# A change to a kernel

A Trainium2 kernel in raw Bass. Each change is traced through the code before it is run; then its result is given, and at the end why.

## The inputs

From the reference program:

~~~python
kernel_name = 'mk_perceiver_d1_seqx_r2_20d557'
~~~

The reference program's inputs, by name, type and shape:

~~~text
x: float32 [128, 32, 512]
ctx_1024: float32 [128, 257, 512]
mask_BxSxS2_ik0: int32 [128, 32, 257]
L0_xattn_Wq: float32 [512, 512]
L0_xattn_bq: float32 [512]
L0_xattn_Wk: float32 [512, 512]
L0_xattn_bk: float32 [512]
L0_xattn_Wv: float32 [512, 512]
L0_xattn_bv: float32 [512]
L0_xattn_Wo: float32 [512, 512]
L0_xattn_bo: float32 [512]
L0_attn_Wqkv: float32 [1536, 512]
L0_attn_Wout: float32 [512, 512]
L0_ffn_W: float32 [8, 512, 512]
L0_ffn_b: float32 [8, 512]
L0_ffn_logits: float32 [8]
L0_ffn_u: float32 [8]
~~~

## The kernel

This version passes the check below. Parts that the changes do not touch are left out, as marked.

~~~python
# ... lines 1 to 3 stand in the diff
F32 = mybir.dt.float32
F32R = mybir.dt.float32r
I32 = mybir.dt.int32
U32 = mybir.dt.uint32
ALU = mybir.AluOpType
ACT = mybir.ActivationFunctionType
AX = mybir.AxisListType
P = 128
B, S, D, H = 128, 32, 512, 16
DK = D // H
KEYS = 257
NK = KEYS - 1
C = D // P
HG = P // DK
TOK = B * S
SUP = 512
NSUP = TOK // SUP
TILES = SUP // P
PAIRS = B // 2
QUADS = B // 4
OPS = 8
SCALE = float(DK) ** -0.5
EPS = 1e-5
MASKED = -1e30
FAR = 3.0e38
def wait(eng, sem, value):
    if not (isinstance(value, int) and value <= 0):
        eng.wait_ge(sem, value)
def product3(eng, out, w_hi, w_lo, m_hi, m_lo):
    last = None
    for c in range(C):
# ... lines 35 to 70 stand in the diff
            return ctx.enter_context(nc.sbuf_tensor("a_" + name, shape, dt))
        def sem(name):
            return ctx.enter_context(nc.semaphore("a_" + name))
        raw = sb("raw", [P, 4, C, D])
        wq_hi = sb("wq_hi", [P, C, D], F32R)
        wq_lo = sb("wq_lo", [P, C, D], F32R)
        last_t = sb("last_t", [P, C, B])
        bq = sb("bq", [P, C])
# ... lines 79 to 91 stand in the diff
        PROJ, TRN, VL = (0, 1), (2, 3), 4
        weights_in = [sem(f"weights_in{k}") for k in range(4)]
        consts_in, last_in, pick_in = sem("consts_in"), sem("last_in"), sem("pick_in")
        pick_act, pick_dve = sem("pick_act"), sem("pick_dve")
        x_in = [sem("x_in0"), sem("x_in1")]
# ... lines 97 to 103 stand in the diff
        q_mm, q_evac = sem("q_mm"), sem("q_evac")
        q_stored = sem("q_stored")
        block = ctx.enter_context(nc.Block())
        hi = (wq_hi, w["wk_hi"], w["wv_hi"], w["wo_hi"])
        lo = (wq_lo, w["wk_lo"], w["wv_lo"], w["wo_lo"])
        @block.sync
        def _(sp):
            def load(s, par):
                wait(sp, transposed, 4 * (s - 1))
                sp.dma_start(x[:, par], io["x"][s].rearrange("t p n -> p t n")).then_inc(x_in[par], 16)
            def store(s):
                sp.wait_ge(q_evac, s * 4 + 4)
                sp.dma_start(scr["q"][s].rearrange("a p n -> p a n"),
                             q[:].rearrange("p a g t -> p a (g t)")).then_inc(q_stored, 16)
# ... lines 118 to 124 left out
            for k in (2, 1, 3):
                sp.dma_start(raw[:, k], io[names[k]]).then_inc(weights_in[k], 16)
            sp.dma_start(last_t[:], io["ctx_last"]).then_inc(last_in, 16)
# ... lines 128 to 142 stand in the diff
            step(0, 0)
# ... lines 144 to 148 left out
            step(NSUP - 2, 0, norm=False)
# ... lines 150 to 157 stand in the diff
                    wait(act, q_mm, (s - 1) * 4)
                act.copy(xt_hi[:, par, c, :], ps[:, TRN[c % 2], :]).then_inc(xt_hi_done, 1)
            def weight(k):
# ... lines 161 to 168 stand in the diff
                        wait(act, q_stored, s * 16)
                    act.activation(q[:, :, g, :], ps[:, PROJ[g % 2], :].rearrange("p (a t) -> p a t", t=64),
                                   ACT.Identity, bias=bqs[:, g:g + 1], scale=SCALE).then_inc(q_evac, 1)
                    if turn:
                        for c in CHUNKS_AFTER[g]:
                            high(s + 1, 1 - par, c)
                if isinstance(s, int) and s < 2:
                    weight((2, 1)[s])
            def select():
# ... lines 178 to 181 left out
                act.activation(pick[:, 1, :], pick[:, 6, :], ACT.Ln, scale=-1.0).then_inc(pick_act, 1)
                act.wait_ge(pick_dve, 2)
                act.activation(pick[:, 4, :], pick[:, 0, :], ACT.Exp, bias=pick[:, 3, 0:1],
# ... lines 185 to 203 stand in the diff
                    dve.tensor_tensor(xt_lo[:, par, c, :], ps[:, TRN[c % 2], :], xt_hi[:, par, c, :].bitcast(F32),
                                      ALU.subtract).then_inc(xt_lo_done, 1)
            def split_low(k, n):
                dve.wait_ge(hi_done, n)
                dve.tensor_tensor(lo[k][:], raw[:, k], hi[k][:].bitcast(F32), ALU.subtract).then_inc(lo_done, 1)
            def step(s, par, norm=True, turn=True):
                if norm:
                    ln(s + 2, par, s // 2 + 2 if isinstance(s, int) else nth[0])
                if turn:
                    lows(s + 1, 1 - par)
                if isinstance(s, int) and s < 2:
                    split_low((2, 1)[s], s + 2)
# ... lines 216 to 244 left out
            with dve.Fori(1, NSUP // 2 - 1) as i:
                nth[0] = i + 2
                step(i * 2, 0)
# ... lines 248 to 253 stand in the diff
                if c == 0:
                    pe.wait_ge(xn_done, s + 1)
                wait(pe, xt_lo_done, s * 4 + (c - 1))
# ... lines 257 to 260 left out
            def step(s, par, norm=True, turn=True):
                pe.wait_ge(xt_lo_done, s * 4 + 4)
                for g in range(C):
                    wait(pe, q_evac, s * 4 + (g - 1))
                    product3(pe, ps[:, PROJ[g % 2], :],
                             lambda c: wq_hi[:, c, g * P:(g + 1) * P], lambda c: wq_lo[:, c, g * P:(g + 1) * P],
                             lambda c: xt_hi[:, par, c, :], lambda c: xt_lo[:, par, c, :]).then_inc(q_mm, 1)
                    if turn:
                        for c in CHUNKS_AFTER[g]:
                            turn_chunk(s + 1, 1 - par, c)
# ... lines 271 to 284 left out
        def _(pool):
            pool.memset(w["ident"][:], 0.0).then_inc(w["ident_ready"], 1)
            pool.wait_ge(w["ident_ready"], 1)
            pool.affine_select(out=w["ident"][:], in_=w["ident"][:], compare_op=ALU.not_equal, fill=1.0,
                               base=0, pattern=[[-1, P]], channel_multiplier=1).then_inc(w["ident_ready"], 1)
def phase_b(nc, io, w, scr):
    with ExitStack() as ctx:
        def sb(name, shape, dt=F32):
# ... lines 293 to 304 stand in the diff
        qb_hi = sb("qb_hi", [P, 2, C, P], F32R)
        qb_lo = sb("qb_lo", [P, 2, C, P], F32R)
        sm = sb("sm", [P, 2, C, KEYS])
        pr = sb("pr", [P, 2, C, KEYS])
# ... lines 309 to 312 left out
        ot = sb("ot", [P, C, P])
        ot_hi = sb("ot_hi", [P, C, P], F32R)
        ot_lo = sb("ot_lo", [P, C, P], F32R)
# ... lines 316 to 332 stand in the diff
        inv_done, norm_done = sem("inv_done"), sem("norm_done")
        pt_mm, pt_evac = sem("pt_mm"), sem("pt_evac")
        pv_mm, o_done = sem("pv_mm"), sem("o_done")
        ot_hi_done, ot_done = sem("ot_hi_done"), sem("ot_done")
        op_mm, xb_done, x2_done, x2_stored = sem("op_mm"), sem("xb_done"), sem("x2_done"), sem("x2_stored")
# ... lines 338 to 341 left out
        FIRST, LAST = 1, PAIRS // 2 - 1
        @block.sync
# ... lines 344 to 366 stand in the diff
            quad_io(0)
            with sp.Fori(FIRST, LAST - 1) as i:
# ... lines 369 to 372 left out
                quad_io(i)
# ... lines 374 to 381 stand in the diff
            def expand(p, par, h, nth):
                if h == 0:
                    pool.wait_ge(q_in[par], nth * 16)
                wait(pool, sc_mm, (p * 2 + (h - 1)) * 4)
# ... lines 386 to 410 left out
        def _(act):
            def step(p, par, attend=True, project=True, ahead=True):
                def evac(n):
                    if not project:
                        return
                    act.wait_ge(proj_mm, p * 8 + (n + 1))
                    if n < 4:
                        if n == 0:
                            wait(act, sc_mm, (p - 1) * 8)
                        act.activation(kt_hi[:, par, n, :, 0:NK], ps[:, PROJ[n % 2], :].rearrange(
                            "p (h k) -> p h k", h=2), ACT.Identity, bias=w["bk"][:, n:n + 1]).then_inc(k_hi_done, 1)
                    else:
                        if n == 4:
                            wait(act, pv_mm, (p - 1) * 2)
                        act.copy(v[:, par, n - 4, :], ps[:, PROJ[n % 2], :]).then_inc(v_done, 1)
# ... lines 426 to 448 left out
                evac(4)
                evac(5)
# ... lines 451 to 456 stand in the diff
            with act.Fori(FIRST, LAST) as i:
# ... lines 458 to 462 left out
        def _(dve):
            def split(p, par, h):
# ... lines 465 to 481 stand in the diff
            def step(p, par, attend=True, project=True, ahead=True):
# ... lines 483 to 503 left out
                def norm(h):
                    if not attend:
                        return
                    b = (p - 1) * 2 + h
                    dve.wait_ge(exp_done, b * 4 + 4)
                    dve.reciprocal(rinv[:, h, :], rsum[:, h, :]).then_inc(inv_done, 1)
                    dve.wait_ge(inv_done, b + 1)
                    for g in range(C):
                        i = dve.tensor_scalar(pr[:, h, g, 0:NK], pr[:, h, g, 0:NK], rinv[:, h, g:g + 1], None,
                                              ALU.mult)
                    i.then_inc(norm_done, 1)
# ... lines 515 to 523 left out
                def quad_out():
                    k = p // 2 - 1 if isinstance(p, int) else loop[0]
                    dve.wait_ge(o_done, k * 4 + 4)
                    wait(dve, op_mm, k)
# ... lines 528 to 533 stand in the diff
                    wait(dve, x2_stored, k * 16)
                    dve.wait_ge(op_mm, k + 1)
                    dve.tensor_tensor(x2[:], ps[:, OUT, :], x[:], ALU.add).then_inc(x2_done, 1)
# ... lines 537 to 545 left out
                if ahead:
                    split(p + 1, 1 - par, 0)
                norm(1)
# ... lines 549 to 554 stand in the diff
            bk_cols = w["bk"][:].unsqueeze(2).unsqueeze(3).to_broadcast([P, C, 2, 2])
            for par in range(2):
                dve.tensor_copy(kt_hi[:, par, :, :, NK:], bk_cols).then_inc(bk_ready, 1)
            dve.wait_ge(bk_ready, 2)
            for par in range(2):
# ... lines 560 to 567 stand in the diff
            with dve.Fori(FIRST, LAST) as i:
# ... lines 569 to 574 left out
        def _(pe):
            def step(p, par, attend=True, project=True, ahead=True):
# ... lines 577 to 656 left out
                project_block(7)
# ... lines 658 to 665 stand in the diff
                loop[0] = i
# ... lines 667 to 670 left out
def phase_c(nc, io, w, scr):
    with ExitStack() as ctx:
        def sb(name, shape, dt=F32):
# ... lines 674 to 718 stand in the diff
        TURN3 = 7
        LAG = 3
        def steps(eng, step):
# ... lines 722 to 725 left out
            step(NSUP - 1, more=False)
        @block.sync
# ... lines 728 to 761 stand in the diff
                               pattern=[[1, P]], channel_multiplier=-1).then_inc(consts, 1)
            pool.wait_ge(consts, 3)
            blocks = causal[:].rearrange("p (b q) -> p b q", q=S)
            pool.affine_select(out=blocks, in_=blocks, compare_op=ALU.is_ge, fill=0.0, base=0,
                               pattern=[[-S, P // S], [0, S]], channel_multiplier=1).then_inc(consts, 1)
            pool.wait_ge(consts, 4)
# ... lines 768 to 783 stand in the diff
        def _(act):
            def high(s, c, mm, hi_sem, hi, free, count):
# ... lines 786 to 789 left out
            def step(s, prev=True, more=True):
                def evac(n):
                    act.wait_ge(qkv_mm, s * 12 + (n + 1))
                    bank = ps[:, PROJ[n % 2], :]
# ... lines 794 to 799 stand in the diff
                                               bank[r].rearrange("p (t q) -> p t q", q=P), ACT.Copy, scale=SCALE)
                    elif n < 8:
                        i = act.copy(k[:, n - 4, :], bank)
# ... lines 803 to 861 stand in the diff
                                  ALU.subtract).then_inc(lo_sem, 1)
            def ffn_add(s, t):
                if t == 0:
                    dve.wait_ge(xb_done, s + 1)
# ... lines 866 to 885 stand in the diff
                for t in range(TILES):
                    if prev:
# ... lines 888 to 923 stand in the diff
                low(NSUP - 1, c, t3_hi, t3_lo, xt3_hi, xt3_lo)
            for t in range(TILES):
                ffn_add(NSUP - 1, t)
        @block.tensor
        def _(pe):
# ... lines 929 to 937 left out
            def tile_product(s, t, x_hi, x_lo, n, mm, done, before, count):
# ... lines 939 to 943 left out
                product3(pe, ps[:, PROJ[t % 2], :], lambda c: x_hi[:, c, r], lambda c: x_lo[:, c, r],
                         lambda c: w_hi[n][:, c, :], lambda c: w_lo[n][:, c, :]).then_inc(mm, 1)
# ... lines 946 to 951 stand in the diff
                        wait(pe, x3_done, s * 4 + (n - 1))
                    out = ps[:, PROJ[n % 2], :]
# ... lines 954 to 971 left out
                def values(n):
# ... lines 973 to 979 stand in the diff
                        r = slice(j * DK, (j + 1) * DK)
# ... lines 981 to 983 left out
                    for j in range(HG):
                        r = slice(j * DK, (j + 1) * DK)
                        m = pr[:, g, j * P:(j + 1) * P]
# ... lines 987 to 1011 stand in the diff
            pe.wait_ge(t3_lo, NSUP * 4)
            for t in range(TILES):
                tile_product(NSUP - 1, t, xt3_hi, xt3_lo, 4, ffn_mm, y_done, x3_done, NSUP * 4)
def program(nc, io):
    scr_q = nc.dram_tensor("q_scratch", [PAIRS, P, C * 64], F32, kind="Internal").ap()
    scr_x2 = nc.dram_tensor("x2_scratch", [QUADS, P, D], F32, kind="Internal").ap()
    scr = {
        "q": scr_q.rearrange("(s a) p n -> s a p n", s=NSUP),
        "q_pairs": scr_q.rearrange("a p (g t) -> a p g t", g=C),
        "x2": scr_x2,
# ... lines 1022 to 1037 stand in the diff
            phase_b(nc, io, w, scr)
        phase_c(nc, io, w, scr)
def kernel(**inputs):
# ... lines 1041 to 1044 left out
    ctx = a["ctx_1024"]
# ... lines 1046 to 1065 left out
    io = dict(t)
# ... lines 1067 to 1073 left out
        io[n] = t[n].rearrange("(c p) n -> p c n", p=P)
# ... lines 1075 to 1077 left out
~~~

## The check

Each version is built for the chip and then run in the instruction-level simulator with its race detector on. The run must end, and the outputs must be finite and agree with the reference within bounds. A version can fail by a data race, a semaphore race, a deadlock, NaN or inf, wrong values, a read of memory that it has not written, or a refusal by the build. The simulator fills memory that was never written with NaN and refuses most reads of bytes that still belong to an earlier tile.

## Change 1, to the kernel above

~~~diff
--- before.py
+++ after.py
@@ -1,3 +1,4 @@
+import math
 from contextlib import ExitStack
 import concourse.bass as bass
 from concourse import mybir
@@ -35,36 +36,60 @@
         for k, (w, m) in enumerate(((w_hi, m_hi), (w_hi, m_lo), (w_lo, m_hi))):
             last = eng.matmul(out, w(c), m(c), start=(c == 0 and k == 0), stop=(c == C - 1 and k == 2))
     return last
-def normalise(dve, x, xn, stats, mv, small, gate, var_ready, seed_ready, done, step_sem, base, n):
+def normalise(dve, x, xn, w, done, step_sem, base):
+    stats, mv, small = w["stats"], w["mv"], w["small"]
+    v, y, t2 = small[:, 0, :], small[:, 1, :], small[:, 2, :]
     for t in range(TILES):
         i = dve.bn_stats(stats[:, t, :], x[:, t, :])
     i.then_inc(step_sem, 1)
     dve.wait_ge(step_sem, base + 1)
-    dve.memset(gate, 0.0)
+    dve.memset(w["gate"][:], 0.0)
     for t in range(TILES):
         i = dve.bn_aggr(mv[:, t, :], stats[:, t, :])
     i.then_inc(step_sem, 1)
     dve.wait_ge(step_sem, base + 2)
-    dve.tensor_scalar(small[:, 0, :], mv[:, :, 1], EPS, None, ALU.add).then_inc(var_ready, 1)
-    dve.wait_ge(seed_ready, n + 1)
-    dve.tensor_tensor(small[:, 2, :], small[:, 1, :], small[:, 1, :], ALU.mult).then_inc(step_sem, 1)
+    dve.tensor_scalar(v, mv[:, :, 1], EPS, None, ALU.add).then_inc(step_sem, 1)
     dve.wait_ge(step_sem, base + 3)
-    dve.tensor_tensor(small[:, 2, :], small[:, 2, :], small[:, 0, :], ALU.mult).then_inc(step_sem, 1)
-    dve.wait_ge(step_sem, base + 4)
-    dve.tensor_scalar(small[:, 2, :], small[:, 2, :], -0.5, 1.5, ALU.mult, ALU.add).then_inc(step_sem, 1)
-    dve.wait_ge(step_sem, base + 5)
-    dve.tensor_tensor(small[:, 1, :], small[:, 1, :], small[:, 2, :], ALU.mult).then_inc(step_sem, 1)
-    dve.wait_ge(step_sem, base + 6)
+    dve.tensor_scalar(y.bitcast(I32), v.bitcast(I32), -0.5, MAGIC, ALU.mult, ALU.add).then_inc(step_sem, 1)
+    for k in range(NEWTON):
+        dve.wait_ge(step_sem, base + (4 + 3 * k))
+        dve.scalar_tensor_tensor(t2, v, -0.5, y, ALU.mult, ALU.mult).then_inc(step_sem, 1)
+        dve.wait_ge(step_sem, base + (5 + 3 * k))
+        dve.tensor_tensor(t2, t2, y, ALU.mult).then_inc(step_sem, 1)
+        dve.wait_ge(step_sem, base + (6 + 3 * k))
+        dve.scalar_tensor_tensor(y, t2, 1.5, y, ALU.add, ALU.mult).then_inc(step_sem, 1)
+    dve.wait_ge(step_sem, base + LN_STEPS)
     for t in range(TILES):
         i = dve.tensor_scalar(xn[:, t, :], x[:, t, :], mv[:, t, 0:1], small[:, 1, t:t + 1],
                               ALU.subtract, ALU.mult)
     i.then_inc(done, 1)
-LN_STEPS = 6
-def rsqrt_seed(act, small, var_ready, half_sem, seed_ready, n):
-    act.wait_ge(var_ready, n + 1)
-    act.activation(small[:, 3, :], small[:, 0, :], ACT.Ln).then_inc(half_sem, 1)
-    act.wait_ge(half_sem, n + 1)
-    act.activation(small[:, 1, :], small[:, 3, :], ACT.Exp, scale=-0.5).then_inc(seed_ready, 1)
+MAGIC = 1597463007.0
+NEWTON = 3
+LN_STEPS = 4 + 3 * NEWTON
+def split_context(dve, w, p, par, h):
+    raw = w["ctx"][:, par, h]
+    keys = slice(h * NK, (h + 1) * NK)
+    for c in range(C):
+        i = dve.tensor_scalar(w["split_hi"][:, par, c, keys], raw[:, c, 0:NK], raw[:, c, NK:KEYS],
+                              None, ALU.subtract)
+    i.then_inc(w["cx_hi_done"], 1)
+    dve.wait_ge(w["cx_hi_done"], p * 2 + (h + 1))
+    for c in range(C):
+        i = dve.scalar_tensor_tensor(w["split_lo"][:, par, c, keys], raw[:, c, 0:NK], raw[:, c, NK:KEYS],
+                                     w["split_hi"][:, par, c, keys].bitcast(F32), ALU.subtract, ALU.subtract)
+    i.then_inc(w["cx_done"], 1)
+def load_context(sp, io, w, p, par):
+    for h in range(2):
+        sp.dma_start(w["ctx"][:, par, h], io["ctx"][p * 2 + h]).then_inc(w["ctx_in"][par], 16)
+def self_weight_high(act, w, n):
+    act.wait_ge(w["w_in"][n], 16)
+    act.copy(w["c_hi"][n].rearrange("p c n -> p (c n)"),
+             w["staging"][n].rearrange("p c n -> p (c n)")).then_inc(w["w_hi_done"], 1)
+def self_weight_low(dve, w, n):
+    dve.wait_ge(w["w_hi_done"], n + 1)
+    dve.tensor_tensor(w["c_lo"][n].rearrange("p c n -> p (c n)"), w["staging"][n].rearrange("p c n -> p (c n)"),
+                      w["c_hi"][n].bitcast(F32).rearrange("p c n -> p (c n)"),
+                      ALU.subtract).then_inc(w["w_lo_done"], 1)
 def phase_a(nc, io, w, scr):
     with ExitStack() as ctx:
         def sb(name, shape, dt=F32):
@@ -79,13 +104,8 @@
         bqs = sb("bqs", [P, C])
         bv = sb("bv", [P, C])
         x = sb("x", [P, 2, TILES, D])
-        xt_hi = sb("xt_hi", [P, 2, C, SUP], F32R)
-        xt_lo = sb("xt_lo", [P, 2, C, SUP], F32R)
+        xt_hi, xt_lo = w["split_hi"], w["split_lo"]
         q = sb("q", [P, SUP // 64, C, 64])
-        stats = sb("stats", [P, TILES, 6])
-        mv = sb("mv", [P, TILES, 2])
-        small = sb("small", [P, 4, TILES])
-        gate = sb("gate", [1, 1])
         pick = sb("pick", [1, 8, OPS])
         best = sb("best", [1, OPS])
         ps = ctx.enter_context(nc.psum_tensor("a_ps", [P, 8, 512], F32))
@@ -97,7 +117,6 @@
         hi_done, lo_done = sem("hi_done"), sem("lo_done")
         bqs_done = sem("bqs_done")
         vl_mm, vl_done = sem("vl_mm"), sem("vl_done")
-        var_ready, half, seed_ready = sem("var_ready"), sem("half"), sem("seed_ready")
         step_sem, xn_done = sem("ln_step"), sem("xn_done")
         transposed = sem("transposed")
         xt_hi_done, xt_lo_done = sem("xt_hi_done"), sem("xt_lo_done")
@@ -128,15 +147,20 @@
             sp.dma_start(pick[:, 0, :], io["logits"]).then_inc(pick_in, 16)
             sp.dma_start(pick[:, 1, :], io["u"]).then_inc(pick_in, 16)
             load(2, 0)
+            load(3, 1)
             store(0)
-            load(3, 1)
+            load(4, 0)
             store(1)
-            with sp.Fori(1, NSUP // 2 - 1) as i:
-                for par in range(2):
-                    load(i * 2 + (2 + par), par)
-                    store(i * 2 + par)
-            store(NSUP - 2)
-            store(NSUP - 1)
+            with sp.Fori(1, NSUP // 2 - 2) as i:
+                load(i * 2 + 3, 1)
+                store(i * 2)
+                load(i * 2 + 4, 0)
+                store(i * 2 + 1)
+            load(NSUP - 1, 1)
+            load_context(sp, io, w, 0, 0)
+            load_context(sp, io, w, 1, 1)
+            for s in range(NSUP - 4, NSUP):
+                store(s)
             sp.wait_ge(q_stored, 16 * NSUP)
         CHUNKS_AFTER = ((0, 1), (2,), (3,), ())
         def steps(eng, step, before_last):
@@ -150,8 +174,6 @@
             step(NSUP - 1, 1, norm=False, turn=False)
         @block.scalar
         def _(act):
-            def seed(s):
-                rsqrt_seed(act, small, var_ready, half, seed_ready, s)
             def high(s, par, c):
                 act.wait_ge(transposed, s * 4 + (c + 1))
                 if c == 0:
@@ -161,8 +183,6 @@
                 act.wait_ge(weights_in[k], 16)
                 act.copy(hi[k][:], raw[:, k]).then_inc(hi_done, 1)
             def step(s, par, norm=True, turn=True):
-                if norm:
-                    seed(s + 2)
                 for g in range(C):
                     act.wait_ge(q_mm, s * 4 + (g + 1))
                     if g == 0:
@@ -185,19 +205,16 @@
                                accum_out=pick[:, 5, 0:1]).then_inc(pick_act, 1)
                 act.wait_ge(pick_act, 3)
                 act.activation(pick[:, 6, 0:1], pick[:, 5, 0:1], ACT.Ln).then_inc(pick_act, 1)
-            seed(0)
             weight(0)
             for c in range(C):
                 high(0, 0, c)
-            seed(1)
             act.wait_ge(bqs_done, 1)
             steps(act, step, select)
         @block.vector
         def _(dve):
             def ln(s, par, nth):
                 dve.wait_ge(x_in[par], nth * 16)
-                normalise(dve, x[:, par], x[:, par], stats, mv, small, gate[:], var_ready, seed_ready,
-                          xn_done, step_sem, s * LN_STEPS, s)
+                normalise(dve, x[:, par], x[:, par], w, xn_done, step_sem, s * LN_STEPS)
             def lows(s, par):
                 for c in range(C):
                     dve.wait_ge(xt_hi_done, s * 4 + (c + 1))
@@ -248,6 +265,10 @@
                 step(i * 2 + 1, 1)
             select()
             step(NSUP - 2, 0, norm=False)
+            dve.wait_ge(q_mm, (NSUP - 1) * 4)
+            dve.wait_ge(w["ctx_in"][0], 32)
+            split_context(dve, w, 0, 0, 0)
+            split_context(dve, w, 0, 0, 1)
         @block.tensor
         def _(pe):
             def turn_chunk(s, par, c):
@@ -293,12 +314,10 @@
             return ctx.enter_context(nc.sbuf_tensor("b_" + name, shape, dt))
         def sem(name):
             return ctx.enter_context(nc.semaphore("b_" + name))
-        raw = sb("raw", [P, 2, 2, C, KEYS])
-        cx_hi = sb("cx_hi", [P, 2, C, 2 * NK], F32R)
-        cx_lo = sb("cx_lo", [P, 2, C, 2 * NK], F32R)
+        cx_hi, cx_lo = w["split_hi"], w["split_lo"]
         kt_hi = sb("kt_hi", [P, 2, C, 2, KEYS + 1], F32R)
         kt_lo = sb("kt_lo", [P, 2, C, 2, KEYS + 1], F32R)
-        v = sb("v", [P, 2, 4, D])
+        v = w["v"]
         mask_raw = sb("mask_raw", [P, 2, KEYS], I32)
         mask = sb("mask", [P, 2, 2, KEYS])
         qt = sb("qt", [P, 2, C, 64])
@@ -316,17 +335,16 @@
         x = sb("x", [P, D])
         x2 = sb("x2", [P, D])
         bo = sb("bo", [P, D])
-        gate = sb("gate", [1, 2 * C])
+        gate = sb("gates", [1, 2 * C])
         one = sb("one", [P, 1])
         ps = ctx.enter_context(nc.psum_tensor("b_ps", [P, 8, 512], F32))
         PROJ, SC, PT, OUT = (0, 1), (2, 3, 4), (5, 6), 7
-        ctx_in = [sem("ctx_in0"), sem("ctx_in1")]
         q_in = [sem("q_in0"), sem("q_in1")]
         mask_in, x_in, bo_in = sem("mask_in"), sem("x_in"), sem("bo_in")
         zeroed, bk_ready = sem("zeroed"), sem("bk_ready")
         qb_hi_done = sem("qb_hi_done")
         mask_ready, qb_ready = sem("mask_ready"), sem("qb_ready")
-        cx_hi_done, cx_done = sem("cx_hi_done"), sem("cx_done")
+        ctx_in, cx_done = w["ctx_in"], w["cx_done"]
         proj_mm = sem("proj_mm")
         k_hi_done, k_done, v_done = sem("k_hi_done"), sem("k_done"), sem("v_done")
         sc_mm, masked, exp_done = sem("sc_mm"), sem("masked"), sem("exp_done")
@@ -344,23 +362,24 @@
         def _(sp):
             def load_ctx(p, par):
                 wait(sp, cx_done, (p - 1) * 2)
-                for h in range(2):
-                    sp.dma_start(raw[:, par, h], io["ctx"][p * 2 + h]).then_inc(ctx_in[par], 16)
+                load_context(sp, io, w, p, par)
             def load_small(p, par):
                 wait(sp, mask_ready, p)
                 for j in range(HG):
                     sp.dma_start(mask_raw[j * S:(j + 1) * S], io["mask"][p]).then_inc(mask_in, 16)
                 wait(sp, qb_ready, (p - 1) * 8)
                 sp.dma_start(qt[:, par], scr["q_pairs"][p]).then_inc(q_in[par], 16)
-            def quad_io(k):
+            def residual_in(k):
                 wait(sp, x2_done, k)
                 sp.dma_start(x[:], io["x_tiles"][k]).then_inc(x_in, 16)
+            def result_out(k):
                 sp.wait_ge(x2_done, k + 1)
                 sp.dma_start(scr["x2"][k], x2[:]).then_inc(x2_stored, 16)
+            def quad_io(k):
+                residual_in(k)
+                result_out(k)
             sp.dma_start(bo[:], io["bo"].partition_broadcast(P)).then_inc(bo_in, 16)
-            load_ctx(0, 0)
             load_small(0, 0)
-            load_ctx(1, 1)
             for p in range(3):
                 load_ctx(p + 2, p % 2)
                 load_small(p + 1, 1 - p % 2)
@@ -374,8 +393,16 @@
             load_ctx(PAIRS - 1, 1)
             load_small(PAIRS - 2, 0)
             load_small(PAIRS - 1, 1)
+            sp.wait_ge(cx_done, (PAIRS - 1) * 2)
+            sp.wait_ge(x2_stored, 16 * TILES)
+            sp.dma_start(w["xl"], scr["x2_sup"][0]).then_inc(w["xl_in"], 16)
             quad_io(QUADS - 2)
-            quad_io(QUADS - 1)
+            residual_in(QUADS - 1)
+            sp.wait_ge(cx_done, PAIRS * 2)
+            sp.dma_start(w["staging"][0], io["wqkv"][0]).then_inc(w["w_in"][0], 16)
+            sp.wait_ge(pv_mm, (PAIRS - 1) * 2)
+            sp.dma_start(w["staging"][1], io["wqkv"][1]).then_inc(w["w_in"][1], 16)
+            result_out(QUADS - 1)
             sp.wait_ge(x2_stored, 16 * QUADS)
         @block.gpsimd
         def _(pool):
@@ -451,6 +478,10 @@
                 pt_out(1)
                 evac(6)
                 evac(7)
+                if not project:
+                    act.wait_ge(proj_mm, PAIRS * 8)
+                    self_weight_high(act, w, 0)
+                    self_weight_high(act, w, 1)
             step(0, 0, attend=False)
             step(1, 1)
             step(2, 0)
@@ -465,17 +496,7 @@
                 if h == 0:
                     wait(dve, proj_mm, (p - 1) * 8)
                     dve.wait_ge(ctx_in[par], in_count(p))
-                for c in range(C):
-                    i = dve.tensor_scalar(cx_hi[:, par, c, h * NK:(h + 1) * NK], raw[:, par, h, c, 0:NK],
-                                          raw[:, par, h, c, NK:KEYS], None, ALU.subtract)
-                i.then_inc(cx_hi_done, 1)
-                dve.wait_ge(cx_hi_done, p * 2 + (h + 1))
-                for c in range(C):
-                    i = dve.scalar_tensor_tensor(cx_lo[:, par, c, h * NK:(h + 1) * NK], raw[:, par, h, c, 0:NK],
-                                                 raw[:, par, h, c, NK:KEYS],
-                                                 cx_hi[:, par, c, h * NK:(h + 1) * NK].bitcast(F32),
-                                                 ALU.subtract, ALU.subtract)
-                i.then_inc(cx_done, 1)
+                split_context(dve, w, p, par, h)
             loop = [None]
             def in_count(p):
                 return 32 * (p // 2 + 1) if isinstance(p, int) else loop[0] * 32 + 64
@@ -528,6 +549,9 @@
                     dve.tensor_copy(ot_hi[:], ot[:]).then_inc(ot_hi_done, 1)
                     dve.wait_ge(ot_hi_done, k + 1)
                     dve.tensor_tensor(ot_lo[:], ot[:], ot_hi[:].bitcast(F32), ALU.subtract).then_inc(ot_done, 1)
+                    if not project:
+                        self_weight_low(dve, w, 0)
+                        self_weight_low(dve, w, 1)
                     dve.wait_ge(x_in, k * 16 + 16)
                     dve.tensor_tensor(x[:], x[:], bo[:], ALU.add).then_inc(xb_done, 1)
                     dve.wait_ge(xb_done, k + 1)
@@ -549,6 +573,9 @@
                 out(0)
                 if ahead:
                     split(p + 1, 1 - par, 1)
+                elif project:
+                    dve.wait_ge(w["xl_in"], 16)
+                    normalise(dve, w["xl"], w["xl"], w, w["xn2_done"], w["ln2_step"], 0)
                 out(1)
                 if attend and par == 0:
                     quad_out()
@@ -560,8 +587,6 @@
                 dve.tensor_tensor(kt_lo[:, par, :, :, NK:], bk_cols, kt_hi[:, par, :, :, NK:].bitcast(F32),
                                   ALU.subtract).then_inc(bk_ready, 1)
             dve.wait_ge(bo_in, 16)
-            split(0, 0, 0)
-            split(0, 0, 1)
             step(0, 0, attend=False)
             step(1, 1)
             step(2, 0)
@@ -658,8 +683,8 @@
                 if attend and par == 0:
                     out_projection()
             loop = [None]
+            step(0, 0, attend=False)
             pe.wait_ge(bk_ready, 4)
-            step(0, 0, attend=False)
             step(1, 1)
             step(2, 0)
             with pe.Fori(FIRST, LAST) as i:
@@ -674,45 +699,37 @@
             return ctx.enter_context(nc.sbuf_tensor("c_" + name, shape, dt))
         def sem(name):
             return ctx.enter_context(nc.semaphore("c_" + name))
-        NW = 5
-        w_hi = [sb(f"w_hi{k}", [P, C, D], F32R) for k in range(NW)]
-        w_lo = [sb(f"w_lo{k}", [P, C, D], F32R) for k in range(NW)]
-        xl = sb("xl", [P, TILES, D])
-        res = sb("res", [P, TILES, D])
+        w_hi = [w["c_hi"][0], w["c_hi"][1], sb("wv_hi", [P, C, D], F32R)[:], sb("wout_hi", [P, C, D], F32R)[:],
+                w["wo_hi"][:]]
+        w_lo = [w["c_lo"][0], w["c_lo"][1], sb("wv_lo", [P, C, D], F32R)[:], sb("wout_lo", [P, C, D], F32R)[:],
+                w["wo_lo"][:]]
+        xl, res = w["xl"], w["res"]
         xn3 = sb("xn3", [P, TILES, D])
-        xt2_hi = sb("xt2_hi", [P, C, SUP], F32R)
-        xt2_lo = sb("xt2_lo", [P, C, SUP], F32R)
-        xt3_hi = sb("xt3_hi", [P, C, SUP], F32R)
-        xt3_lo = sb("xt3_lo", [P, C, SUP], F32R)
+        (xt2_hi, xt2_lo), (xt3_hi, xt3_lo) = ((w["split_hi"][:, k], w["split_lo"][:, k]) for k in range(2))
         qb = sb("qb", [P, C, TILES, SUP])
-        k = sb("k", [P, C, SUP])
-        v = sb("v", [P, TILES, D])
+        k, v = w["v"][:, 0], w["v"][:, 1]
         pr = sb("pr", [P, 4, SUP])
-        rden = sb("rden", [P, SUP])
+        rden = sb("rden", [P, 2, SUP])
         ot = sb("ot", [P, C, P])
+        E_LOW, E_HIGH = math.exp(-10.0), math.exp(10.0)
         causal = sb("causal", [P, P])
         ones = sb("ones", [P, DK])
         bf = sb("bf", [P, D])
-        stats = sb("stats", [P, TILES, 6])
-        mv = sb("mv", [P, TILES, 2])
-        small = sb("small", [P, 4, TILES])
-        gate = sb("gate", [1, 1])
         ps = ctx.enter_context(nc.psum_tensor("c_ps", [P, 8, 512], F32))
         PROJ, TRN, SC, OT, DEN = (0, 1), (2, 3), (4, 5), (6, 2), (7, 3)
-        staging = (k, v, pr, res, xn3)
-        w_in = [sem(f"w_in{n}") for n in range(NW)]
-        w_hi_done, w_lo_done = sem("w_hi_done"), sem("w_lo_done")
-        bf_in, xl_in, res_in, stored = sem("bf_in"), sem("xl_in"), sem("res_in"), sem("stored")
+        w = dict(w, c_hi=w_hi, c_lo=w_lo, staging=w["staging"] + (v, pr[:], xn3[:]))
+        w_in, w_lo_done = w["w_in"], w["w_lo_done"]
+        bf_in, xl_in, res_in, stored = sem("bf_in"), w["xl_in"], sem("res_in"), sem("stored")
         consts = sem("consts")
         zeroed = sem("zeroed")
-        var2, half2, seed2, step2, xn2_done = (sem(n) for n in ("var2", "half2", "seed2", "step2", "xn2_done"))
-        var3, half3, seed3, step3, xn3_done = (sem(n) for n in ("var3", "half3", "seed3", "step3", "xn3_done"))
+        step2, xn2_done = w["ln2_step"], w["xn2_done"]
+        step3, xn3_done = sem("ln3_step"), sem("xn3_done")
         t2_mm, t2_hi, t2_lo = sem("t2_mm"), sem("t2_hi"), sem("t2_lo")
         t3_mm, t3_hi, t3_lo = sem("t3_mm"), sem("t3_hi"), sem("t3_lo")
         qkv_mm, qkv_evac = sem("qkv_mm"), sem("qkv_evac")
-        sc_mm, clipped, exp_done, pr_done, pv_mm = (
-            sem(n) for n in ("sc_mm", "clipped", "exp_done", "pr_done", "pv_mm"))
-        den_done, o_done, o_hi, o_lo = (sem(n) for n in ("den_done", "o_done", "o_hi", "o_lo"))
+        sc_mm, exp_done, pr_done, pv_mm, den_done = (
+            sem(n) for n in ("sc_mm", "exp_done", "pr_done", "pv_mm", "den_done"))
+        o_raw, o_done, o_hi, o_lo = (sem(n) for n in ("o_raw", "o_done", "o_hi", "o_lo"))
         out_mm, x3_done, xb_done, ffn_mm, y_done = (
             sem(n) for n in ("out_mm", "x3_done", "xb_done", "ffn_mm", "y_done"))
         block = ctx.enter_context(nc.Block())
@@ -728,34 +745,34 @@
         def _(sp):
             def load_xl(s):
                 wait(sp, t2_mm, s * 4)
-                sp.dma_start(xl[:], scr["x2_sup"][s]).then_inc(xl_in, 16)
+                sp.dma_start(xl, scr["x2_sup"][s]).then_inc(xl_in, 16)
             def load_res(s):
                 wait(sp, stored, s * 16)
-                sp.dma_start(res[:], scr["x2_sup"][s]).then_inc(res_in, 16)
+                sp.dma_start(res, scr["x2_sup"][s]).then_inc(res_in, 16)
             def store(s):
                 sp.wait_ge(y_done, s * 4 + 4)
-                sp.dma_start(io["out"][s], res[:]).then_inc(stored, 16)
+                sp.dma_start(io["out"][s], res).then_inc(stored, 16)
             def step(s, prev=True, more=True):
                 if more:
                     load_xl(s + 1)
                 if prev:
                     store(s - 1)
                 load_res(s)
-            load_xl(0)
-            for n in range(4):
-                sp.dma_start(staging[n][:], io["wqkv"][n] if n < 3 else io["wout"]).then_inc(w_in[n], 16)
+            sp.dma_start(w["staging"][2], io["wqkv"][2]).then_inc(w_in[2], 16)
+            sp.dma_start(w["staging"][3], io["wout"]).then_inc(w_in[3], 16)
             chosen = sp.alloc_register("chosen")
             sp.reg_load(chosen, w["choice"][0:1, 0:1])
             choice = sp.snap(chosen, min_val=0, max_val=OPS - 1)
             sp.dma_start(xn3[:], io["W"][choice]).then_inc(w_in[4], 16)
             sp.dma_start(bf[:], io["b"][choice].partition_broadcast(P)).then_inc(bf_in, 16)
-            sp.wait_ge(w_lo_done, 4)
             steps(sp, step)
             store(NSUP - 1)
             sp.wait_ge(stored, 16 * NSUP)
         @block.gpsimd
         def _(pool):
-            pool.memset(causal[:], 1.0).then_inc(consts, 1)
+            for g in range(C):
+                pool.memset(qb[:, g], 0.0).then_inc(zeroed, 1)
+            pool.memset(causal[:], E_HIGH).then_inc(consts, 1)
             pool.memset(ones[:], 1.0).then_inc(consts, 1)
             pool.wait_ge(consts, 2)
             pool.affine_select(out=causal[:], in_=causal[:], compare_op=ALU.is_ge, fill=0.0, base=0,
@@ -768,16 +785,22 @@
             pool.wait_ge(bf_in, 16)
             def add_bias(s):
                 pool.wait_ge(xn3_done, s + 1)
-                pool.tensor_tensor(res[:], res[:], bf[:].unsqueeze(1).to_broadcast([P, TILES, D]),
+                pool.tensor_tensor(res, res, bf[:].unsqueeze(1).to_broadcast([P, TILES, D]),
                                    ALU.add).then_inc(xb_done, 1)
             def step(s, prev=True, more=True):
                 if prev:
                     add_bias(s - 1)
-                for n in range(16):
-                    pool.wait_ge(exp_done, s * 16 + (n + 1))
-                    m = pr[:, n % 4, :].rearrange("p (j q) -> p j q", j=HG)
-                    pool.tensor_tensor(m, m, causal[:].unsqueeze(1).to_broadcast([P, HG, P]),
-                                       ALU.mult).then_inc(pr_done, 1)
+                def o_low(t):
+                    pool.wait_ge(o_hi, s * 4 + (t + 1))
+                    pool.tensor_tensor(xt3_lo[:, :, t * P:(t + 1) * P], ot[:],
+                                       xt3_hi[:, :, t * P:(t + 1) * P].bitcast(F32), ALU.subtract).then_inc(o_lo, 1)
+                for t in range(TILES):
+                    pool.wait_ge(den_done, s * 16 + (4 * t + 4))
+                    pool.wait_ge(o_raw, s * 4 + (t + 1))
+                    pool.tensor_tensor(ot[:].rearrange("p c q -> p (c q)"),
+                                       ot[:].rearrange("p c q -> p (c q)"), rden[:, t % 2],
+                                       ALU.mult).then_inc(o_done, 1)
+                    o_low(t)
             steps(pool, step)
             add_bias(NSUP - 1)
         @block.scalar
@@ -794,6 +817,8 @@
                     if n < 4:
                         if n == 0:
                             wait(act, pv_mm, s * 16)
+                        if not prev:
+                            act.wait_ge(zeroed, n + 1)
                         for j in range(HG):
                             r = slice(j * DK, (j + 1) * DK)
                             i = act.activation(qb[r, n, :, j * P:(j + 1) * P],
@@ -803,59 +828,52 @@
                     else:
                         i = act.copy(v[:, n - 8, :], bank)
                     i.then_inc(qkv_evac, 1)
+                def o_out(t):
+                    act.wait_ge(pv_mm, s * 16 + (4 * t + 4))
+                    wait(act, o_lo, s * 4 + t)
+                    act.copy(ot[:].rearrange("p c q -> p (c q)"), ps[:, OT[t % 2], :]).then_inc(o_raw, 1)
                 def o_high(t):
                     act.wait_ge(o_done, s * 4 + (t + 1))
                     if t == 0:
                         wait(act, ffn_mm, s * 4)
                     act.copy(xt3_hi[:, :, t * P:(t + 1) * P], ot[:]).then_inc(o_hi, 1)
-                evac(0)
-                if prev:
-                    rsqrt_seed(act, small, var3, half3, seed3, s - 1)
-                evac(1)
-                evac(2)
-                if more:
-                    rsqrt_seed(act, small, var2, half2, seed2, s + 1)
-                for n in range(3, 12):
+                for n in range(12):
                     evac(n)
                     if prev and 0 <= n - TURN3 < C:
                         high(s - 1, n - TURN3, t3_mm, t3_hi, xt3_hi, out_mm, s * 4)
+                    if not prev and n in (3, 7):
+                        self_weight_high(act, w, 3 + (n == 7))
                 if more:
                     for c in range(C):
                         high(s + 1, c, t2_mm, t2_hi, xt2_hi, qkv_mm, s * 12 + 12)
+                if not prev:
+                    act.wait_ge(w_lo_done, 4)
                 for n in range(16):
-                    act.wait_ge(clipped, s * 16 + (n + 1))
-                    act.activation(pr[:, n % 4, :], pr[:, n % 4, :], ACT.Exp).then_inc(exp_done, 1)
-                    if n % 4 == 2 and n > 4:
-                        o_high(n // 4 - 1)
+                    act.wait_ge(sc_mm, s * 16 + (n + 1))
+                    wait(act, pv_mm, s * 16 + (n - 3))
+                    act.activation(pr[:, n % 4, :], ps[:, SC[n % 2], :], ACT.Exp).then_inc(exp_done, 1)
+                    if n % 4 == 3 and n > 4:
+                        o_out(n // 4 - 1)
+                    if n % 4 == 1 and n > 8:
+                        o_high(n // 4 - 2)
+                o_high(2)
+                o_out(3)
                 o_high(3)
-            rsqrt_seed(act, small, var2, half2, seed2, 0)
-            for n in range(3):
-                act.wait_ge(w_in[n], 16)
-                act.copy(w_hi[n][:].rearrange("p c n -> p (c n)"),
-                         staging[n][:].rearrange("p a b -> p (a b)")).then_inc(w_hi_done, 1)
             for c in range(C):
                 high(0, c, t2_mm, t2_hi, xt2_hi, None, 0)
-            for n in range(3, NW):
-                act.wait_ge(w_in[n], 16)
-                act.copy(w_hi[n][:].rearrange("p c n -> p (c n)"),
-                         staging[n][:].rearrange("p a b -> p (a b)")).then_inc(w_hi_done, 1)
-            act.wait_ge(w_lo_done, 5)
-            act.wait_ge(zeroed, 1)
+            self_weight_high(act, w, 2)
             steps(act, step)
-            rsqrt_seed(act, small, var3, half3, seed3, NSUP - 1)
             for c in range(C):
                 high(NSUP - 1, c, t3_mm, t3_hi, xt3_hi, out_mm, NSUP * 4)
         @block.vector
         def _(dve):
             def ln2(s):
                 dve.wait_ge(xl_in, s * 16 + 16)
-                normalise(dve, xl, xl, stats, mv, small, gate[:], var2, seed2, xn2_done, step2,
-                          s * LN_STEPS, s)
+                normalise(dve, xl, xl, w, xn2_done, step2, s * LN_STEPS)
             def ln3(s):
                 dve.wait_ge(x3_done, s * 4 + 4)
                 wait(dve, t3_mm, s * 4)
-                normalise(dve, res, xn3, stats, mv, small, gate[:], var3, seed3, xn3_done, step3,
-                          s * LN_STEPS, s)
+                normalise(dve, res, xn3, w, xn3_done, step3, s * LN_STEPS)
             def low(s, c, hi_sem, lo_sem, hi, lo):
                 dve.wait_ge(hi_sem, s * 4 + (c + 1))
                 dve.tensor_tensor(lo[:, c, :], ps[:, TRN[c % 2], :], hi[:, c, :].bitcast(F32),
@@ -866,20 +884,25 @@
                 dve.wait_ge(ffn_mm, s * 4 + (t + 1))
                 dve.tensor_tensor(res[:, t, :], ps[:, PROJ[t % 2], :], res[:, t, :], ALU.add).then_inc(y_done, 1)
             def step(s, prev=True, more=True):
-                def norm(t):
-                    dve.wait_ge(pv_mm, s * 16 + (4 * t + 4))
-                    dve.reciprocal(rden[:], ps[:, DEN[t % 2], :]).then_inc(den_done, 1)
-                    dve.wait_ge(den_done, s * 4 + (t + 1))
-                    dve.tensor_tensor(ot[:].rearrange("p c q -> p (c q)"), ps[:, OT[t % 2], :], rden[:],
-                                      ALU.mult).then_inc(o_done, 1)
-                def o_low(t):
-                    dve.wait_ge(o_hi, s * 4 + (t + 1))
-                    dve.tensor_tensor(xt3_lo[:, :, t * P:(t + 1) * P], ot[:],
-                                      xt3_hi[:, :, t * P:(t + 1) * P].bitcast(F32), ALU.subtract).then_inc(o_lo, 1)
+                def divide(n):
+                    t, g = n // 4, n % 4
+                    if g == 0:
+                        dve.wait_ge(pv_mm, s * 16 + (n + C))
+                        wait(dve, o_done, s * 4 + (t - 1))
+                    dve.reciprocal(rden[:, t % 2, g * P:(g + 1) * P],
+                                   ps[:, DEN[t % 2], g * P:(g + 1) * P]).then_inc(den_done, 1)
+                def mask(n):
+                    dve.wait_ge(exp_done, s * 16 + (n + 1))
+                    m = pr[:, n % 4, :].rearrange("p (j q) -> p j q", j=HG)
+                    dve.scalar_tensor_tensor(m, m, E_LOW, causal[:].unsqueeze(1).to_broadcast([P, HG, P]),
+                                             ALU.max, ALU.min).then_inc(pr_done, 1)
                 if prev:
                     ln3(s - 1)
                 if more:
                     ln2(s + 1)
+                if not prev:
+                    self_weight_low(dve, w, 3)
+                    self_weight_low(dve, w, 4)
                 if prev:
                     for c in range(C):
                         low(s - 1, c, t3_hi, t3_lo, xt3_hi, xt3_lo)
@@ -888,36 +911,22 @@
                         ffn_add(s - 1, t)
                     if more:
                         low(s + 1, t, t2_hi, t2_lo, xt2_hi, xt2_lo)
+                if not prev:
+                    dve.wait_ge(consts, 4)
                 for n in range(16):
-                    dve.wait_ge(sc_mm, s * 16 + (n + 1))
-                    wait(dve, pv_mm, s * 16 + (n - 3))
-                    dve.tensor_scalar(pr[:, n % 4, :], ps[:, SC[n % 2], :], 10.0, -10.0, ALU.min,
-                                      ALU.max).then_inc(clipped, 1)
-                    if n > 4 and n % 4 == 2:
-                        norm(n // 4 - 1)
-                    if n > 4 and n % 4 == 3:
-                        o_low(n // 4 - 1)
-                norm(3)
-                o_low(3)
+                    mask(n)
+                    if n >= LAG + C:
+                        divide(n - LAG - C)
+                for n in range(16 - LAG - C, 16):
+                    divide(n)
                 dve.wait_ge(res_in, s * 16 + 16)
                 for t in range(TILES):
                     dve.wait_ge(out_mm, s * 4 + (t + 1))
                     dve.tensor_tensor(res[:, t, :], ps[:, PROJ[t % 2], :], res[:, t, :],
                                       ALU.add).then_inc(x3_done, 1)
-            def split_low(n):
-                dve.wait_ge(w_hi_done, n + 1)
-                dve.tensor_tensor(w_lo[n][:].rearrange("p c n -> p (c n)"),
-                                  staging[n][:].rearrange("p a b -> p (a b)"),
-                                  w_hi[n][:].bitcast(F32).rearrange("p c n -> p (c n)"),
-                                  ALU.subtract).then_inc(w_lo_done, 1)
-            ln2(0)
-            dve.memset(qb[:], 0.0).then_inc(zeroed, 1)
-            for n in range(3):
-                split_low(n)
             for c in range(C):
                 low(0, c, t2_hi, t2_lo, xt2_hi, xt2_lo)
-            for n in range(3, NW):
-                split_low(n)
+            self_weight_low(dve, w, 2)
             steps(dve, step)
             ln3(NSUP - 1)
             for c in range(C):
@@ -946,6 +955,8 @@
             def step(s, prev=True, more=True):
                 pe.wait_ge(t2_lo, s * 4 + 4)
                 for n in range(12):
+                    if not prev and n in (0, 8):
+                        pe.wait_ge(w_lo_done, 2 + n // 8)
                     if n >= 2:
                         pe.wait_ge(qkv_evac, s * 12 + (n - 1))
                     else:
@@ -973,7 +984,8 @@
                     t, g = n // 4, n % 4
                     pe.wait_ge(pr_done, s * 16 + (n + 1))
                     if g == 0:
-                        wait(pe, o_done, s * 4 + (t - 1))
+                        wait(pe, o_raw, s * 4 + (t - 1))
+                        wait(pe, den_done, s * 16 + (4 * t - 4))
                         if t == 1 and more:
                             pe.wait_ge(t2_lo, s * 4 + 8)
                     for j in range(HG):
@@ -987,25 +999,27 @@
                         i = pe.matmul(ps[r, DEN[t % 2], g * P:(g + 1) * P], ones[:], m, start=True, stop=True)
                     i.then_inc(pv_mm, 1)
                 pe.wait_ge(qkv_evac, s * 12 + 12)
+                if not prev:
+                    pe.wait_ge(consts, 4)
                 for n in range(16):
                     t, g = n // 4, n % 4
-                    wait(pe, clipped, s * 16 + (n - 1))
+                    wait(pe, exp_done, s * 16 + (n - 1))
                     pe.matmul(ps[:, SC[n % 2], :], k[:, g, t * P:(t + 1) * P], qb[:, g, t, :],
                               start=True, stop=True).then_inc(sc_mm, 1)
                     if n >= LAG:
                         values(n - LAG)
                 for n in range(16 - LAG, 16):
                     values(n)
+                if not prev:
+                    pe.wait_ge(w_lo_done, 5)
                 for t in range(TILES):
                     pe.wait_ge(o_lo, s * 4 + (t + 1))
                     if prev:
                         tile_product(s, t, xt3_hi, xt3_lo, 3, out_mm, x3_done, y_done, s * 4)
                     else:
                         tile_product(s, t, xt3_hi, xt3_lo, 3, out_mm, x3_done, qkv_evac, s * 12 + 12)
-            pe.wait_ge(consts, 4)
             for c in range(C):
                 turn_chunk(0, c, xl, xn2_done, t2_mm, t2_lo)
-            pe.wait_ge(w_lo_done, 5)
             steps(pe, step)
             for c in range(C):
                 turn_chunk(NSUP - 1, c, xn3, xn3_done, t3_mm, t3_lo)
@@ -1022,16 +1036,29 @@
         "x2_sup": scr_x2.rearrange("(s t) p n -> s p t n", s=NSUP),
     }
     with ExitStack() as ctx:
-        w = {
-            "ident": ctx.enter_context(nc.sbuf_tensor("ident", [P, P], F32)),
-            "choice": ctx.enter_context(nc.sbuf_tensor("choice", [1, OPS], U32)),
-            "ident_ready": ctx.enter_context(nc.semaphore("ident_ready")),
-        }
+        def sb(name, shape, dt=F32):
+            return ctx.enter_context(nc.sbuf_tensor(name, shape, dt))
+        def sem(name):
+            return ctx.enter_context(nc.semaphore(name))
+        w = {"ident": sb("ident", [P, P]), "choice": sb("choice", [1, OPS], U32),
+             "split_hi": sb("split_hi", [P, 2, C, SUP], F32R), "split_lo": sb("split_lo", [P, 2, C, SUP], F32R),
+             "stats": sb("stats", [P, TILES, 6]), "mv": sb("mv", [P, TILES, 2]),
+             "small": sb("small", [P, 3, TILES]), "gate": sb("gate", [1, 1])}
+        for name in ("wk", "wv", "wo"):
+            for part in ("hi", "lo"):
+                w[f"{name}_{part}"] = sb(f"{name}_{part}", [P, C, D], F32R)
+        raw = sb("raw", [P, 2, 2 * C * KEYS])
+        w["ctx"] = raw[:].rearrange("p a (h c k) -> p a h c k", h=2, c=C)
+        w["xl"], w["res"] = (raw[:, k, 0:TILES * D].rearrange("p (t n) -> p t n", n=D) for k in range(2))
+        w["c_hi"], w["c_lo"] = ((w[f"wk_{part}"][:], w[f"wv_{part}"][:]) for part in ("hi", "lo"))
+        w["v"] = sb("v", [P, 2, 4, D])
+        w["staging"] = (w["res"], w["v"][:, 0])
+        for name in ("ident_ready", "cx_hi_done", "cx_done", "xl_in", "xn2_done", "ln2_step", "w_hi_done",
+                     "w_lo_done"):
+            w[name] = sem(name)
+        w["ctx_in"] = [sem("ctx_in0"), sem("ctx_in1")]
+        w["w_in"] = [sem(f"w_in{n}") for n in range(5)]
         with ExitStack() as cross:
-            for name in ("wk", "wv", "wo"):
-                for part in ("hi", "lo"):
-                    w[f"{name}_{part}"] = cross.enter_context(
-                        nc.sbuf_tensor(f"{name}_{part}", [P, C, D], F32R))
             w["v_last"] = cross.enter_context(nc.sbuf_tensor("v_last", [P, B, C], F32))
             w["bk"] = cross.enter_context(nc.sbuf_tensor("bk", [P, C], F32))
             phase_a(nc, io, w, scr)
~~~

### Trace

1. Hunks in diff order.
 - `normalise`: `rsqrt_seed` goes. A bit-trick seed and three Newton rounds come in, with `LN_STEPS = 13`.
 - New helpers: `split_context`, `load_context`, `self_weight_high`, `self_weight_low`.
 - Phase A: `xt_hi/xt_lo` become `w["split_*"]`. The sync loads are reordered. Contexts 0 and 1 are loaded there, and pair 0 is split there.
 - Phase B: raw, cx and v become shared buffers. `xl`, `staging[0]` and `staging[1]` are loaded at its end, with the first normalise and two weight splits. The PE `bk_ready` wait moves after `step(0)`.
 - Phase C: buffers overlay the shared ones. The clip moves after exp (`E_LOW`, causal at `E_HIGH`). The attention output goes ACT `o_out` -> Pool multiply -> ACT `o_high` -> Pool `o_low`, with DVE doing `mask` and `divide`. The new semaphore is `o_raw`, and `den_done` now counts per chunk.
 - `program`: shared tensors and semaphores.

2. `normalise` counts. bn_stats gives 1, bn_aggr 2, v 3, the seed 4. k=0 waits 4, 5, 6 and leaves 7; k=2 waits 10, 11, 12 and leaves 13. The closing wait `base + LN_STEPS` is base+13, and the bases step by 13. The seed rounds integers near 1e9 to 24 bits, about 64 units, which is small against the trick's own error. Each round forms (-0.5·v·y·y + 1.5)·y, which is the right iteration.

3. Phase A loads, NSUP = 8. `load(s)` waits transposed 4(s-1).
 - load(3) needs 8, reached in PE step 0. load(4) needs 12, reached in step 1, whose q evacuation needs `q_stored` 16 from the earlier store(0).
 - The loop runs once, i=1: load(5) needs 16 with store(1) issued, store(2), load(6) needs 20, store(3).
 - load(7) needs 24, reached in step 4, which needs `q_stored` 64 from store(3).
 No cycle here.

4. Could `split_context(…0,0…)` overwrite `xt_hi[:,0]` while it is read? DVE waits q_mm 28, which is steps 0 to 6. Step 7 reads parity 1. Closed. `ctx_in[0]` at 32 covers both of its DMAs.

5. Phase B overlays.
 - `xl` is parity 0 of raw. Its load waits `cx_done` 126 (pairs 0..62) and `x2_stored` 64 (quads 0..3). Stores are serial because DVE waits `x2_stored, k*16`.
 - `staging[0]` is parity 1, behind `cx_done` 128. `staging[1]` is `v[:,0]`, behind pv_mm 126, so pair 62 has been read.
 - ACT writes wk_hi/wv_hi after proj_mm 512. DVE writes the low parts after `w_hi_done`.
 - These loads precede `result_out(31)`, so the last `quad_out` is fed.

6. Space in phase C, in bytes per partition. Shared: ident 512, choice 32, split 32768, small buffers 180, weights 49152, raw 16448, v 16384, which makes 115476. Own: 32768 + 8192 + 32768 + 8192 + 4096 + 2048 + 512 + 128 + 2048 = 90752. The sum 206228 is about 6,600 below about 212,800. Phase B grows by about 180 bytes.

7. Phase C staging. `v` as `staging[2]` is overwritten by evac(8), after PE waits `w_lo_done` 3. `pr` is protected by ACT's `w_lo_done, 4`. `xn3` is next written by ln3(0) in step 1, after PE's wait for `w_lo_done, 5` feeds out_mm. `qb` zeroing is met by `act.wait_ge(zeroed, n + 1)`. The new multiply on Pool touches only SBUF (`ot`, `rden`), so Pool's lack of PSUM access is not breached.

8. PSUM in attention. `SC[n%2]` is reused after exp_done n-1, so exp n-2 is done. `OT/DEN[t%2]` wait o_raw t-1 and den_done 4t-4, which cover tile t-2. `rden` slot t%2 waits o_done t-1. Reuse is ordered.

9. Is the new four-engine chain live? Step s=0 by hand.
 ACT loop: exp(n) waits sc_mm n+1 and pv_mm n-3, then increments exp_done.
 - n=7: `n % 4 == 3 and n > 4` gives o_out(0), which waits pv_mm 4. values(3) needs mask(3) only, so it runs; `wait(act, o_lo, 0)` is free. o_raw becomes 1.
 - n=8: exp gives exp_done 9.
 - n=9: exp gives exp_done 10. Then `if n % 4 == 1 and n > 8: o_high(n // 4 - 2)` is o_high(0), which waits `o_done` 1.

10. Who raises o_done to 1? Pool, t=0: `pool.wait_ge(den_done, s * 16 + (4 * t + 4))` asks for den_done 4, besides o_raw 1. den_done rises by one per `divide`, so divide(3) must complete.

11. DVE loop: `mask(n)` and then `if n >= LAG + C: divide(n - LAG - C)`, with LAG=3 and C=4.
 - n=7: mask(7) waits exp_done 8, then divide(0), den_done 1.
 - n=8: exp_done 9, divide(1), den_done 2.
 - n=9: exp_done 10, divide(2), den_done 3.
 - n=10: mask(10) waits `exp_done, s * 16 + (n + 1)` = 11, and only then comes divide(3).
 exp_done 11 comes from exp(10), which stands on ACT behind o_high(0).

12. Can any queue slip past? The Trainium skill's PSUM page gives ScalarE, VectorE and GpSimdE strict FIFO queues, so exp(10) cannot pass ACT's wait and divide(3) cannot pass mask(10). `exp_done` and `den_done` each have one incrementing site in the printed phase C code. Both start at zero for s=0, since they are phase C semaphores. An earlier release by another engine is therefore absent.

13. The cycle is: ACT waits o_done 1 -> Pool waits den_done 4 -> DVE waits exp_done 11 -> ACT. PE cannot break it, since it increments none of `o_done`, `den_done` and `exp_done`. The threshold does not depend on timing: exp_done stops at 10 and den_done at 3. Every s would add the same offsets.

14. Weighing. Phases A and B and the opening of C showed ordered handovers and satisfiable counts. The attention loop of the first step in phase C stops on every schedule, before any output is stored. The forecast is a hang in the simulator, ahead of any value comparison.

Verdict before the run: it deadlocks (chance of passing: 3 in 100).

### Result

The version deadlocked.

~~~text
DeadlockException: Deadlock detected!
simulate(): machine quiescent with 52 timeline(s) still parked — deadlock:
  core 0 I-4281: parked on SemWait { wait: SyncWait { sync_type: semaphore, id: 196, ant_name: Some("c_y_done"), wait_mode: sem_ge_imm, wait_value: Some(4), wait_reg: None }, receive_overhead_ns: 0 }
  core 0 I-4343: parked on SemWait { wait: SyncWait { sync_type: semaphore, id: 187, ant_name: Some("c_den_done"), wait_mode: sem_ge_imm, wait_value: Some(4), wait_reg: None }, receive_overhead_ns: 8 }
  core 0 I-4552: parked on SemWait { wait: SyncWait { sync_type: semaphore, id: 189, ant_name: Some("c_o_done"), wait_mode: sem_ge_imm, wait_value: Some(1), wait_reg: None }, receive_overhead_ns: 8 }
  core 0 I-5153: parked on SemWait { wait: SyncWait { sync_type: semaphore, id: 184, ant_name: Some("c_exp_done"), wait_mode: sem_ge_imm, wait_value: Some(11), wait_reg: None }, receive_overhead_ns: 7 }
[cut]
~~~

## Trying a fix

Steps 9 to 13 of the trace found this cycle. In the message, `c_o_done` at 1 is the scalar engine in `o_high(0)`, `c_den_done` at 4 is Pool's tile 0, and `c_exp_done` at 11 is `mask(10)`. `c_y_done` at 4 is the downstream `store(0)`; the list is cut.

~~~diff
--- before.py
+++ after.py
@@ -855,5 +855,5 @@
                     if n % 4 == 3 and n > 4:
                         o_out(n // 4 - 1)
-                    if n % 4 == 1 and n > 8:
+                    if n % 4 == 2 and n > 8:
                         o_high(n // 4 - 2)
                 o_high(2)
~~~

`exp(10)` now precedes `o_high(0)`, so `mask(10)` and `divide(3)` can run and raise `den_done` to 4. Likewise `exp(14)` precedes `o_high(1)`, which needs `divide(7)` after `mask(14)`. `o_out(1)` at n=11 and `o_out(2)` at n=15 still follow the `o_high` whose `o_lo` they need, and the tail keeps tile 2 and tile 3. Counts and space stay unchanged. The remaining risk is a race or a numeric fault behind the hang. Chance of passing: 85 in 100.

The patched version passed the check.

The pass confirms that step 0 and the later steps end in the simulator and that the values agree there; the patched version was not run on a chip. The patch cures the cycle and adds no wait. It only moves `o_high(0)` and `o_high(1)` behind one more exp in the scalar engine's order. The printed code shows no second place to mend, since the tail calls stand behind every exp.

## Why change 1 failed

The deciding rule is the code's wait order plus in-order queues, which the Trainium skill's PSUM page gives as strict FIFO for ScalarE, VectorE and GpSimdE. Before the change DVE divided and multiplied a whole tile in `norm(n // 4 - 1)`, in the same trip as ACT's `o_high(n // 4 - 1)`, and that needed no later exp. A chip would hang on the same counts (not run).

The trace in hindsight. Steps 9 to 13 decided it; the stopping values in step 13, recounted from the code, fit the parked waits.

The deadlock run got as far as the attention loop of phase C, so phases A and B and the opening of phase C end, as steps 3 and 5 expected for their loads. The patched version also bears out the buffer and PSUM ordering of steps 4, 7 and 8, in the simulator only.

Step 12 rested on the printed lines for the single increment sites, with some phase C lines left out. The pass shows no second fault behind the hang.

To carry over. When work on one tile is handed around several in-order engines inside a software-pipelined loop, write the lag of each stage in loop trips, and check that no engine waits for a result that needs, directly or through other engines, a later instruction of that same engine.
